# A change to a kernel

A Trainium2 kernel in Tile. Each change is traced through the code before it is run; then its result is given, and at the end why.

## The inputs

The reference program's inputs, by name, type and shape:

~~~text
L0_attn_a_x: float32 [4, 512, 128]
L0_attn_a_W: float32 [400, 128]
L0_attn_b_Wi: float32 [128, 128]
L0_attn_b_Wf: float32 [128, 128]
L0_attn_b_Wg: float32 [128, 128]
L0_attn_b_conv_i: float32 [128, 4]
L0_attn_b_conv_f: float32 [128, 4]
L0_attn_b_g_norm_weight: float32 [128]
L0_attn_b_Wo: float32 [128, 128]
L0_ffn_gate_w: float32 [8, 128]
L0_ffn_expert_bias: float32 [8]
L0_ffn_w1: float32 [8, 128, 352]
L0_ffn_w2: float32 [8, 352, 128]
L0_ffn_w3: float32 [8, 128, 352]
~~~

## The kernel

This version passes the check below. Parts that the changes do not touch are left out, as marked.

~~~python
from contextlib import ExitStack
import concourse.bass as bass
import concourse.tile as tile
from concourse import mybir
from concourse.masks import make_identity
from concourse._compat import with_exitstack
FP = mybir.dt.float32
BF = mybir.dt.bfloat16
I32 = mybir.dt.int32
AF = mybir.ActivationFunctionType
ALU = mybir.AluOpType
AX = mybir.AxisListType
PSUM = bass.MemoryType.PSUM
P = 128
LN_EPS = 1e-5
ATT_EPS = 1e-7
RMS_EPS = 1e-5
NEG = -1.0e30
LOW = -3.0e38
ET = mybir.EngineType
BIAS = {"PE": 0.0, "DVE": 0.15, "ACT": 0.0, "POOL": 0.0, "SP": 0.0}
class Val:
    def __init__(self, kind, tile=None):
        self.kind, self.t = kind, tile
        self.users, self.end, self.slot = 0, 0.0, None
        self.parts = {}
class Op:
    def __init__(self, engs, fn, vals, pri, late, size, table):
        self.engs, self.fn, self.vals, self.pri, self.late = engs, fn, vals, pri, late
        self.size, self.table = size, table
        self.preds, self.succs, self.waits = set(), [], 0
        self.ready, self.fin, self.eng = 0.0, 0.0, None
class Plan:
    HOP = 0.2
    LULL, PART, FILL = 0.6, 0.7, 0.22
    def __init__(self, slots, pairs):
        self.free = {k: [[0.0, t] for t in ts] for k, ts in slots.items()}
        self.pairs = [[0.0, 0.0, t] for t in pairs]
        self.ops = []
        self.table = "ln"
        self.sent = 0
        self.log, self.fills = [], []
    def op(self, engs, fn, r=(), w=(), pri=0.0, late=None, after=(), hold=(), size=0.0,
           table=None):
        vals = list(hold)
        for v in hold:
            v.users += 1
        o = Op(dict(engs), fn, vals, pri, late, size, table)
        o.preds.update(after)
        for how, items in ((0, r), (1, w)):
            for it in items:
                v, part = it if isinstance(it, tuple) else (it, None)
                if v not in vals:
                    vals.append(v)
                    v.users += 1
                hit = v.parts if part is None else [p for p in (part, None) if p in v.parts]
                for p in hit:
                    o.preds.update(v.parts[p][0])
                    if how:
                        o.preds.update(v.parts[p][1])
        for how, items in ((0, r), (1, w)):
            for it in items:
                v, part = it if isinstance(it, tuple) else (it, None)
                if how:
                    if part is None:
                        v.parts = {}
                    v.parts[part] = ([o], [])
                else:
                    if part is None and v.parts:
                        for p in v.parts:
                            v.parts[p][1].append(o)
                    else:
                        v.parts.setdefault(part, ([], []))[1].append(o)
        o.preds.discard(o)
        self.ops.append(o)
        return o
    def room(self, v):
        if v.kind == "b1":
            got = [
                (max(p[h], 0.0), p[1 - h] is not None, i, h)
                for i, p in enumerate(self.pairs) for h in range(2) if p[h] is not None
            ]
        elif v.kind == "b2":
            got = [
                (max(p[0], p[1]), False, i, 0)
                for i, p in enumerate(self.pairs) if p[0] is not None and p[1] is not None
            ]
        else:
            got = [(s[0], False, i, 0) for i, s in enumerate(self.free[v.kind]) if s[0] is not None]
        return got
    def pick(self, v, t):
        got = self.room(v)
        return min((max(a, t), sib, a, i, h) for a, sib, i, h in got)
    def take(self, v, t):
        at, _, _, i, h = self.pick(v, t)
        if v.kind == "b1":
            v.t = self.pairs[i][2][:, h, :]
            self.pairs[i][h] = None
        elif v.kind == "b2":
            v.t = self.pairs[i][2]
            self.pairs[i][0] = self.pairs[i][1] = None
        else:
            v.t = self.free[v.kind][i][1]
            self.free[v.kind][i][0] = None
        v.slot = (i, h)
    def give(self, v):
        i, h = v.slot
        if v.kind == "b1":
            self.pairs[i][h] = v.end
        elif v.kind == "b2":
            self.pairs[i][0] = self.pairs[i][1] = v.end
        else:
            self.free[v.kind][i][0] = v.end
    def run(self):
        for o in self.ops:
            o.waits = len(o.preds)
            for p in o.preds:
                p.succs.append(o)
        ready = sorted((o for o in self.ops if not o.waits), key=lambda o: o.pri)
        clock = {"PE": 0.0, "DVE": 2.1, "ACT": 3.6, "POOL": 0.0, "SP": 0.0}
        left = len(self.ops)
        moved = 0.0
        while left:
            best = self.choose(ready, clock, True) or self.choose(ready, clock, False)
            assert best, [(o.pri, [v.kind for v in o.vals if v.kind and v.slot is None]) for o in ready]
            start, o, e = best
            ready.remove(o)
            if e == "PE":
                self.lull(clock[e], start)
            for v in o.vals:
                if v.kind and v.slot is None:
                    self.take(v, start)
            o.eng = e
            clock[e] = start + o.engs[e]
            if o.table and self.table not in o.table:
                clock[e] += 1.3
                self.table = o.table[0]
            o.fin = clock[e] + (self.HOP if o.late is None else o.late)
            if o.late is not None and e in ("SP", "ACT"):
                moved = max(moved, clock[e]) + o.size
                o.fin = moved + o.late
            o.fn({"PE": self.nc.tensor, "DVE": self.nc.vector, "ACT": self.nc.scalar,
                  "POOL": self.nc.gpsimd, "SP": self.nc.sync}[e])
            if e == "POOL":
                self.sent = max(0, self.sent - 1)
            self.log.append((start, clock[e], e, o))
            left -= 1
            for v in o.vals:
                v.users -= 1
                v.end = max(v.end, o.fin)
                if v.kind and not v.users:
                    self.give(v)
            for s in o.succs:
                s.waits -= 1
                s.ready = max(s.ready, clock[e] if s.engs.keys() == {e} and o.late is None else o.fin)
                if not s.waits:
                    k = 0
                    while k < len(ready) and ready[k].pri <= s.pri:
                        k += 1
                    ready.insert(k, s)
    def lull(self, t0, t1):
        n = int(((t1 - t0) * self.PART - 0.1) / self.FILL)
        free = [(p[h], i, h) for i, p in enumerate(self.pairs) for h in range(2)
                if p[h] is not None and p[h] <= t0 + 0.1]
        if t1 - t0 < self.LULL or n < 1 or t0 < 2.5 or not free:
            return
        _, i, h = min(free)
        for _ in range(n):
            self.nc.tensor.matmul(self.pairs[i][2][:, h, 0 : self.idle.shape[1]], self.idle, self.idle,
                                  start=True, stop=True)
        self.pairs[i][h] = t0 + n * self.FILL
        self.fills.append((t0, t1, n))
    def choose(self, ready, clock, keep):
        now = min(clock.values())
        kept = set()
        cand = {e: [] for e in clock}
        for o in ready:
            at = o.ready
            need = [v for v in o.vals if v.kind and v.slot is None]
            ok = True
            if need:
                groups = {"ps" if v.kind in ("b1", "b2") else v.kind for v in need}
                if groups & kept:
                    continue
                for v in need:
                    if not self.room(v):
                        ok = False
                alike = [[v for v in need if v.kind == c] for c in {v.kind for v in need}]
                alike = [vs for vs in alike if len(vs) > 1]
                if ok and any(len(self.room(vs[0])) < len(vs) for vs in alike):
                    ok = False
                if not ok:
                    if keep and at <= now + 2.0:
                        kept |= groups
                    continue
                for vs in alike:
                    at = max(at, sorted(a for a, _, _, _ in self.room(vs[0]))[len(vs) - 1])
                for v in need:
                    at = max(at, self.pick(v, at)[0])
            e = min(o.engs, key=lambda e: max(clock[e], at) + o.engs[e] + BIAS[e])
            cand[e].append((max(clock[e], at), o))
        best = None
        for e, cs in cand.items():
            if not cs:
                continue
            first = min(s for s, _ in cs)
            for s, o in cs:
                if s <= first + 0.15:
                    if best is None or s < best[0]:
                        best = (s, o, e)
                    break
        return best
@with_exitstack
def block_pass(
    ctx: ExitStack,
    tc: tile.TileContext,
    most: int,
    over,
    x: bass.AP,
    W: bass.AP,
    Wi: bass.AP,
    Wf: bass.AP,
    Wg: bass.AP,
    conv_i: bass.AP,
    conv_f: bass.AP,
    g_norm: bass.AP,
    Wo: bass.AP,
# ... lines 228 to 233 left out
):
    nc = tc.nc
    B, T, C = x.shape
    NB = T // P
    NH = W.shape[0] - 3 * C
    HS = C // NH
    HV = HS + 1
    NG = NH // 4
    NE, _, HID = w1.shape
    CK = conv_i.shape[1]
    PAD = CK - 1
    FCH = [(f, min(P, HID - f)) for f in range(0, HID, P)]
    NF_ = len(FCH)
    HT = B // 2 * NB
    ALL = (2 * HT * P + NE * (P - 1)) // P
    NS = min(most, ALL)
    tagn = "all" if over is None else ""
    WE = 2 * HID + NF_ * C
    GR = 4
    RW = C + 1
    NROW = 2 * HT * P
    FIRST, PER = 12, 1
    assert T == 4 * P and C == P and HS == 8 and NH == 16
    const = ctx.enter_context(tc.tile_pool(name="const", bufs=1))
    psum = ctx.enter_context(tc.tile_pool(name="psum", bufs=1, space=PSUM))
    def tile_of(shape, nm, dt=FP):
        return const.tile(shape, dt, tag=nm, name=nm)
    def many(nm, n, shape, dt=FP):
        return [tile_of(shape, f"{nm}{k}", dt) for k in range(n)]
    banks = psum.tile([P, 8, T], FP, tag="ps", name="ps")
# ... lines 264 to 267 left out
    gst = [tile_of([P, 2, 4, T], f"gst{k}", BF) for k in range(2)]
    HP, W3 = P // 2, 3 * P
    padt = many("pd", 4, [P, PAD + T])
    xkt = many("xk", 4, [P, NB, RW])
    plan = Plan(
        {
            "k2": many("k2_", 12, [P, T]),
            "k1": many("k1_", 5, [P, 2 * P]),
            "k4": many("k4_", 6, [P, 2 * T]),
            "dec": many("dec", 4, [P, 2 * W3]),
            "v": vt, "vs": vst, "vo": ot, "gs": gst, "pad": padt,
            "ab": many("ab", 3, [P, P]),
# ... lines 280 to 296 left out
    )
    plan.nc = nc
    op = plan.op
    def fixed(shape, nm, dt=FP):
        return Val(None, tile_of(shape, nm, dt))
    def new(kind):
        return Val(kind)
    def ve(n, ps=False):
        return 0.14 + n * (0.00104 if ps else 0.0009)
    def act(n):
        return 0.16 + n * 0.00084
    def pool(n):
        return 0.3 + n * 0.0019
    def either(n):
        return {"DVE": ve(n, True), "ACT": act(n)}
    def flex(n):
        return {"DVE": ve(n) + 0.1, "POOL": pool(n)}
    def pe(n, passes=2):
        return passes * (0.03 + n * 0.0008)
    def pb(n):
        return 0.03 + n * 0.0006
    def copy(e, dst, src):
        if e is nc.scalar:
            e.copy(dst, src)
        else:
            e.tensor_copy(dst, src)
    def fours(t):
        return t.rearrange("p (n c) -> p n c", n=NB)
# ... lines 325 to 342 left out
    mhalf, aeps = fixed([P, 1], "mhalf"), fixed([P, 1], "aeps")
# ... lines 344 to 348 left out
    plan.idle = ones.t
    def sp(fn, r=(), w=(), pri=0.0, late=2.2, after=(), cost=0.5, size=0.1, q="SP"):
        return op({q: cost}, fn, r, w, pri, late, after, size=size)
    PRE, LATER, INIT = -5000.0, -4000.0, -2500.0
# ... lines 353 to 361 left out
    def pl(fn, r=(), w=(), pri=PRE, n=128):
        return op({"POOL": pool(n)}, fn, r, w, pri)
# ... lines 364 to 372 left out
    op({"DVE": ve(P)}, lambda e: e.tensor_scalar(negm.t, upto.t, -NEG, NEG, ALU.mult, ALU.add),
       r=[upto], w=[negm], pri=INIT)
    op({"DVE": 0.35}, lambda e: e.tensor_copy(
        negd.t[:, 0 : 2 * P].rearrange("p (n c) -> p n c", c=HP),
        negm.t[:, HP:P].unsqueeze(1).to_broadcast([P, 4, HP])), r=[negm], w=[(negd, 2)], pri=INIT)
    for h in range(2):
        op({"DVE": 0.22}, lambda e, rows=slice(h * HP, (h + 1) * HP): e.tensor_copy(
            negd.t[rows, 2 * P : W3].rearrange("p (n c) -> p n c", c=HP),
            negm.t[rows, rows].unsqueeze(1).to_broadcast([HP, 2, HP])), r=[negm], w=[(negd, h)], pri=INIT)
    op({"DVE": ve(P)}, lambda e: e.tensor_copy(identb.t, ident.t), r=[ident], w=[identb], pri=INIT)
    op({"DVE": ve(P)}, lambda e: e.tensor_reduce(
        hsel.t, ident.t.rearrange("p (j g d) -> p g j d", g=NG, d=HS), AX.XY, ALU.add),
       r=[ident], w=[hsel], pri=INIT)
# ... lines 386 to 397 left out
    op({"DVE": ve(P)}, lambda e: e.tensor_tensor(upto_b.t, upto.t, ident.t, ALU.subtract),
       r=[upto, ident], w=[upto_b], pri=-600.0)
# ... lines 400 to 405 left out
    def initial(mark):
        for k, t in enumerate(vt):
            op({"POOL": 1.2}, lambda e, t=t: (
                e.memset(t, 0.0), e.memset(t[:, :, :, 0::2, HS:HV], 1.0)),
               w=[slots_v[k]], pri=INIT + 20 * k, after=mark)
        for k, t in enumerate(vst):
            op({"POOL": 0.9}, lambda e, t=t: (
                e.memset(t, 0.0), e.memset(t[0:HP, 0::2, :, 0::2, HS:HV], 1.0),
                e.memset(t[HP:P, 1::2, :, 0::2, HS:HV], 1.0)),
               w=[slots_v[14 + k]], pri=INIT + 20 * k, after=mark)
        for k, t in enumerate(ot):
            op({"POOL": 1.3}, lambda e, t=t: e.memset(t, 0.0), w=[slots_v[2 + k]],
               pri=INIT + 1 + 20 * k, after=mark)
        for k, t in enumerate(gst):
# ... lines 420 to 429 left out
    ] + [e.transpose(fours(pw.t)[:, 3, :NH], fours(wnat.t)[:NH, 3, :], ident.t[:NH, :NH])],
       r=[wnat, ident], w=[pw], pri=PRE)
    op({"ACT": act(400)}, lambda e: (
        e.copy(wT.t[:, 0:3, :], fours(pw.t)[:, 0:3, :]), e.copy(wT.t[:, 3, :NH], fours(pw.t)[:, 3, :NH])
    ), r=[pw], w=[wT], pri=PRE)
    def later(mark):
# ... lines 436 to 448 left out
        def piece(fn, r, w, size, pri):
            big.append(sp(fn, r=r, w=w, pri=pri, size=size, after=a + big[-1:]))
        def cleared(k):
            n = (NS + 2) // 3
            for c in range(0, NS, n):
                m = min(n, NS - c)
                piece(lambda e, c=c, m=m, k=k: e.dma_start(
                    out=xg[k].t[c * P : (c + m) * P].rearrange("(n p) c -> p n c", p=P),
                    in_=zero.t.unsqueeze(1).to_broadcast([P, m, RW])),
                    [zero], [(xg[k], c)], 2.5, LATER + 10 + k)
# ... lines 459 to 474 left out
        op({"DVE": 0.2}, lambda e: e.tensor_copy(gT.t, pw2.t[:, 0:NE]), r=[pw2], w=[gT], pri=LATER)
        op({"DVE": 0.2}, lambda e: e.tensor_scalar(gn2.t, gn.t, -0.5, None, ALU.mult),
           r=[gn], w=[gn2], pri=LATER)
        dg = new("k2")
        op({"POOL": pool(T)}, lambda e: e.tensor_tensor(
            dg.t.rearrange("p (k c) -> p k c", k=CK),
            ident.t.unsqueeze(1).to_broadcast([P, CK, C]),
# ... lines 482 to 484 left out
        op({"PE": pe(T)}, lambda e: e.matmul(pc.t, ones.t, dg.t, start=True, stop=True),
           r=[ones, dg], w=[pc], pri=-600.0)
        op({"DVE": ve(T, True)}, lambda e: e.tensor_tensor(
            wfk.t, pc.t.rearrange("p (k c) -> p k c", k=CK),
            hw.t[:, 1, :].unsqueeze(1).to_broadcast([P, CK, C]), ALU.mult),
           r=[pc, hw], w=[wfk], pri=-600.0)
    def normed(b, dst, part, pri, start=()):
# ... lines 492 to 496 left out
        op({"DVE": 0.3}, lambda e: [e.bn_aggr(st.t[:, n, 6:8], st.t[:, n, 0:6]) for n in range(NB)],
           r=[st], w=[st], pri=pri)
        op({"POOL": 1.4}, lambda e: (
            e.tensor_scalar(st.t[:, :, 8], st.t[:, :, 7], LN_EPS, None, ALU.add),
            e.tensor_tensor(st.t[:, :, 9], st.t[:, :, 8], mhalf.t[:, 0:1].to_broadcast([P, NB]), ALU.pow),
        ), r=[st, mhalf], w=[st], pri=pri)
        op({"DVE": 0.2}, lambda e: e.scalar_tensor_tensor(
            st.t[:, :, 8], st.t[:, :, 6], -1.0, st.t[:, :, 9], ALU.mult, ALU.mult), r=[st], w=[(st, "b")], pri=pri)
        last = None
        for n in range(NB):
            to = lambda n=n: dst.t[:, part * T + n * P : part * T + (n + 1) * P]
            last = op({"DVE": 0.32, "ACT": 0.4}, lambda e, n=n, to=to: (
                e.activation(to(), xb.t[:, n, :], AF.Identity, scale=st.t[:, n, 9:10], bias=st.t[:, n, 8:9])
                if e is nc.scalar else
                e.tensor_scalar(to(), xb.t[:, n, :], st.t[:, n, 9:10], st.t[:, n, 8:9], ALU.mult, ALU.add)),
               r=[st, xb], w=[(dst, part * NB + n)], pri=pri)
        return last
    def turned(src, part, dst, at, pri):
        ps = new("b1")
        op({"PE": 0.46}, lambda e: [
            e.transpose(ps.t[:, n * P : (n + 1) * P],
                        src.t[:, part * T + n * P : part * T + (n + 1) * P], ident.t)
            for n in range(NB)
        ], r=[(src, part * NB + n) for n in range(NB)] + [ident], w=[ps], pri=pri, hold=[dst])
        op(either(T), lambda e: copy(e, dst.t[:, at : at + T], ps.t), r=[ps], w=[(dst, part)], pri=pri)
    pairs = [(i, j) for j in range(NB - 1) for i in range(j + 1, NB)]
    NF = NB - 1
    n0, n1, n2 = NB * NH, NF * NH, (NF - 1) * NH
    made = {}
    lns, exps, tanhs, silus = [], [], [], []
    done = {}
    def gates(b, pri):
        for n in (4 * (b - 2) + 3,):
            start = [done[n]] if n in done else []
        xn, xnT = new("k2"), new("k2")
        made_norm = normed(b, xn, 0, pri, start)
        if b == 0:
            initial([made_norm])
        turned(xn, 0, xnT, 0, pri)
        pp = new("b2")
        qT, kf, lq, v, vs = new("k2"), new("k2"), new("lq"), new("v"), new("vs")
        op({"PE": 2 * pe(T)}, lambda e: [
            e.matmul(pp.t[:, w, :], wT.t[:, w, :], xnT.t, start=True, stop=True) for w in range(2)
        ], r=[wT, xnT], w=[pp], pri=pri, hold=[qT, kf])
        pr = new("b2")
        wg = wT.t.rearrange("p k c -> p (k c)")[:, 2 * P : 3 * P + NH]
        p4 = lambda: pr.t.rearrange("p k (u c) -> p (k u) c", u=2)
        op({"PE": 1.05}, lambda e: [
            e.matmul(p4()[:, n, 0 : P + NH], xnT.t[:, n * P : (n + 1) * P], wg, start=True, stop=True)
            for n in range(NB)
        ], r=[wT, xnT], w=[pr], pri=pri, hold=[lq, v])
        op(either(T), lambda e: copy(e, qT.t, pp.t[:, 0, :]), r=[pp], w=[qT], pri=pri)
        op(either(T), lambda e: copy(e, kf.t, pp.t[:, 1, :]), r=[pp], w=[kf], pri=pri)
        r4 = lambda: p4()[:, :, P : P + NH]
        lo = lambda: lq.t[:, 0, :].rearrange("p (n h) -> p n h", n=NB)
        ng = lambda: lq.t[:, 1, :].rearrange("p (n h) -> p n h", n=NB)
        op({"DVE": 0.45}, lambda e: (
            e.tensor_scalar(lo(), r4(), 0.0, None, ALU.min),
            e.scalar_tensor_tensor(ng(), lo(), 2.0, r4(), ALU.mult, ALU.subtract),
        ), r=[pr], w=[lq], pri=pri)
        lns.append(op({"ACT": 0.6}, lambda e: (
            e.activation(lq.t[:, 1, :], lq.t[:, 1, :], AF.Exp),
            e.activation(lq.t[:, 1, :], lq.t[:, 1, :], AF.Ln, bias=ones.t[:, 0:1]),
        ), r=[lq, ones], w=[lq], pri=pri))
        for n in range(NB):
            op(either(P), lambda e, n=n: copy(
                e, v.t[:, n, :, 0::2, 0:HS],
                p4()[:, n, 0:P].rearrange("p (m e d) -> p m e d", e=2, d=HS)),
               r=[pr] + slots_v[0:2], w=[(v, n)], pri=pri)
        for n in range(NB):
            at = slice(n % 2 * HP, n % 2 * HP + HP)
            op({"DVE": 0.27} if n % 2 else either(P), lambda e, n=n, at=at: copy(
                e, vs.t[at, n, :, 0::2, 0:HS],
                p4()[0:HP, n, 0:P].rearrange("p (m e d) -> p m e d", e=2, d=HS)),
               r=[pr] + slots_v[14:16], w=[(vs, n)], pri=pri)
        op({"DVE": 0.2}, lambda e: e.tensor_tensor(
            lq.t[:, 0, :], lq.t[:, 0, :], lq.t[:, 1, :], ALU.subtract), r=[lq], w=[lq], pri=pri)
# ... lines 574 to 595 left out
        ], r=[G3, identb], w=[p3], pri=pri, hold=[GT])
        op(either(3 * P), lambda e: copy(e, GT.t, p3v()), r=[p3], w=[GT], pri=pri)
        gd = Val(None, tc.dram_tile([NB * NH, 3, P], BF, name=f"gd{tagn}{b}"))
        sp(lambda e: e.dma_start(out=gd.t, in_=GT.t), r=[GT], w=[gd], pri=pri)
# ... lines 600 to 610 left out
        for k, (i, j) in enumerate(pairs):
            near = i == j + 1
            by = NF + j if near else 2 * NF + i - 2
            op({"POOL": 0.5, "DVE": 0.3}, lambda e, k=k, j=j, near=near, by=by: e.tensor_tensor(
                o.t[:, k, :, 0::2, :],
                v.t[:, j, :, 0::2, :] if near else o.t[:, k - 1, :, 0::2, :],
                a4()[:, by, :, :].unsqueeze(3).to_broadcast([P, NH // 2, 2, HV]), ALU.mult),
               r=[ab] + ([(v, j)] if near else [(o, k - 1)]) + slots_v[2:4], w=[(o, k)], pri=pri + 0.2)
        made[b] = (qT, kf, v, vs, o, ab, gs)
        return mark
    NEAR = [(n * P, P, n * P + HP, 0, n * HP) for n in range(NB)]
    NEAR += [(n * P, HP, n * P, n % 2 * HP, 2 * P + n // 2 * HP) for n in range(NB)]
    ROUND = (
        [(s0, sn, t0, HP, p0, c) for s0, sn, t0, p0, c in NEAR] + [(2 * P, P, W3, P, 0, W3)],
        [(0, P, P, W3, 0, 0), (P, P, 2 * P, P, 0, W3)],
    )
    AT = {(1, 0): (1, 0), (2, 0): (1, P), (3, 0): (1, 2 * P), (2, 1): (1, W3), (3, 2): (0, W3), (3, 1): (2, 0)}
    accs = {}
    def attend(b, g, pri):
        qT, kf, v, vs, o, ab, gs = made[b]
        m, ev = g // 2, g % 2
        n_ = 4 * b + g
        start = [done[n_ - 2]] if n_ > 1 else []
        kT = new("k2")
        op({"POOL": 1.56, "DVE": 0.42}, lambda e: e.tensor_scalar(
            kT.t, kf.t, hsel.t[:, g : g + 1], None, ALU.mult), r=[kf, hsel], w=[kT], pri=pri - 1.0, after=start)
        dec = [new("dec") for _ in range(2)]
        tiles = {}
        def square(rnd, pa, n):
            op({"ACT": act(n) + 0.13}, lambda e: e.activation(pa.t, pa.t, AF.Square, bias=aeps.t),
               r=[pa, aeps], w=[(pa, "o"), (pa, "d")], pri=pri - 0.55 + 0.2 * rnd)
        def decay(half):
            pd = new("b2")
            def go(e):
                for k in range(2):
                    e.matmul(pd.t[:, k, 0:W3], identb.t, negd.t, start=True, stop=False)
                for s0, sn, t0, p0, c in NEAR:
                    for k in range(2):
                        r = 32 * (2 * half + k)
                        e.matmul(pd.t[p0 : p0 + sn, k, c : c + HP], gs.t[r : r + 6, 0, g, s0 : s0 + sn],
                                 gs.t[r : r + 6, 1, g, t0 : t0 + HP], start=False, stop=(c == 2 * P + HP))
                for k in range(2):
                    r = slice(32 * (2 * half + k), 32 * (2 * half + k) + 32)
                    e.matmul(pd.t[:, k, W3:T], kT.t[r, P : 2 * P], qT.t[r, W3:T], start=True, stop=True)
            pa = new("k1")
            tiles[2, half] = (pa, lambda: pa.t.rearrange("p (u c) -> p u c", u=2))
            op({"PE": 1.2}, go,
               r=[identb, negd, kT, qT] + [(gs, (2 * half + k, u)) for k in range(2) for u in range(2)],
               w=[pd], pri=pri - 0.4, after=start, hold=[dec[half], pa])
            exps.append(op({"ACT": act(2 * W3)}, lambda e: e.activation(
                dec[half].t.rearrange("p (k c) -> p k c", k=2), pd.t[:, :, 0:W3], AF.Exp),
               r=[pd], w=[dec[half]], pri=pri - 1.4, table=("ln", "exp")))
            op({"ACT": act(2 * P)}, lambda e: e.activation(tiles[2, half][1](), pd.t[:, :, W3:T], AF.Abs),
               r=[pd], w=[pa], pri=pri - 1.4)
            square(2, pa, 2 * P)
        def scores(rnd, pri):
            n = T
            sps = [new("b2") for _ in range(2)]
            pas = [new("k4") for _ in range(2)]
            def go(e):
                for s0, sn, t0, tn, p0, c in ROUND[rnd]:
                    for hh in range(4):
                        r = slice(32 * hh, 32 * hh + 32)
                        e.matmul(sps[hh // 2].t[p0 : p0 + sn, hh % 2, c : c + tn],
                                 kT.t[r, s0 : s0 + sn], qT.t[r, t0 : t0 + tn], start=True, stop=True)
            op({"PE": 0.95}, go, r=[kT, qT], w=sps, pri=pri, after=start, hold=pas)
            for pr in range(2):
                pa = pas[pr]
                view = lambda pa=pa: pa.t.rearrange("p (u c) -> p u c", u=2)
                tiles[rnd, pr] = (pa, view)
                op(either(2 * n), lambda e, pr=pr, view=view: (
                    e.activation(view(), sps[pr].t[:, :, 0:n], AF.Abs)
                    if e is nc.scalar else e.tensor_scalar(
                        view().bitcast(I32), sps[pr].t[:, :, 0:n].bitcast(I32), 0x7FFFFFFF, None,
                        ALU.bitwise_and)
                ), r=[sps[pr]], w=[pa], pri=pri + 0.05)
                square(rnd, pa, 2 * n)
            return n
        def fade(pr, pri):
            pa, view = tiles[0, pr]
            op({"DVE": ve(2 * W3) + 0.1, "POOL": 2.4}, lambda e: e.tensor_tensor(
                view()[:, :, 0:W3], view()[:, :, 0:W3], dec[pr].t.rearrange("p (u c) -> p u c", u=2), ALU.mult),
               r=[dec[pr], (pa, "d")], w=[(pa, "d")], pri=pri)
        if ev == 0:
            accs[b, m] = (new("b1"), new("b1"))
        od, oo = accs[b, m]
        def lanes(t, k, hh):
            return t[:, k, 2 * hh + m].rearrange("p k w -> p (k w)")[:, HV * ev : HV * ev + 2 * HV]
        def near(pri):
            jobs = [(vs, n, 2 * P + n // 2 * HP, 2 * n) for n in range(NB)] + [(v, n, n * HP, 2 * n + 1) for n in range(NB)]
            def go(e):
                for x, n, c, to in jobs:
                    for hh in range(4):
                        e.matmul(od.t[32 * hh : 32 * hh + 2 * HV, to * HP : (to + 1) * HP],
                                 lanes(x.t, n, hh), tiles[0, hh // 2][1]()[:, hh % 2, c : c + HP],
                                 start=(ev == 0 and to == 0), stop=(ev == 1), skip_group_check=True)
            return op({"PE": 1.0}, go, r=[(tiles[0, pr][0], "d") for pr in range(2)] + [v, vs], w=[od], pri=pri)
        def values(jobs, pri):
            def go(e):
                for i, j in jobs:
                    rnd, c = AT[i, j]
                    for hh in range(4):
                        e.matmul(oo.t[32 * hh : 32 * hh + 2 * HV, (i - 1) * P : i * P],
                                 lanes(o.t, pairs.index((i, j)), hh),
                                 tiles[rnd, hh // 2][1]()[:, hh % 2, c : c + P],
                                 start=(ev == 0 and (i, j) == (1, 0)),
                                 stop=(ev == 1 and j == i - 1), skip_group_check=True)
            return op({"PE": 0.26 * len(jobs)}, go, r=[(tiles[AT[j][0], pr][0], "o") for j in jobs for pr in range(2)] + [o],
                      w=[oo], pri=pri)
        decay(0)
        scores(0, pri - 0.6)
        decay(1)
        scores(1, pri - 0.4)
        for pr in range(2):
            fade(pr, pri)
        values([(1, 0), (2, 0), (3, 0), (2, 1)], pri)
        near(pri + 0.1)
        done[n_] = values([(3, 1), (3, 2)], pri + 0.2)
        if ev == 0:
            return
        pri += 0.3
        ods, oos, pt, yb = new("k2"), new("k2"), new("b2"), new("yb")
        op(either(NF * P), lambda e: copy(e, oos.t[:, 0 : NF * P], oo.t[:, 0 : NF * P]),
           r=[oo], w=[oos], pri=pri)
        op(either(T), lambda e: copy(e, ods.t, od.t), r=[od], w=[ods], pri=pri)
        p8 = lambda: pt.t.rearrange("p k (n c) -> p (k n) c", c=P)
        op({"PE": 0.35}, lambda e: [
            e.transpose(p8()[:, NB + i, :], oos.t[:, i * P : (i + 1) * P], ident.t) for i in range(NF)
        ], r=[oos, ident], w=[(pt, 1)], pri=pri, hold=[yb])
        op({"PE": 0.46}, lambda e: [
            e.transpose(p8()[:, i, :], ods.t[:, i * P : (i + 1) * P], ident.t) for i in range(NB)
        ], r=[ods, ident], w=[(pt, 0)], pri=pri, hold=[yb])
        W2 = 2 * HV
        ptv = lambda: p8().rearrange("p n (h w) -> p n h w", h=4)
        y4 = lambda: yb.t[:, 0, :].rearrange("p (n h w) -> p n h w", n=NB, h=4)
        yo = lambda: yb.t[:, 1, 0 : NF * 4 * W2].rearrange("p (n h w) -> p n h w", n=NF, h=4)
        op({"DVE": 0.35}, lambda e: e.tensor_tensor(
            yo().rearrange("p n h (e w) -> p (n h) e w", e=2),
            ptv()[:, NB : 2 * NB - 1, :, 0:W2].rearrange("p n h (e w) -> p (n h) e w", e=2),
            ab.t.rearrange("p (k h) -> p k h", h=NH)[:, 0:NF, :]
# ... lines 751 to 753 left out
        op({"DVE": 0.2}, lambda e: e.tensor_copy(y4()[:, 0], ptv()[:, 0, :, 0:W2]),
           r=[(pt, 0)], w=[(yb, 0)], pri=pri)
        op({"DVE": 0.4}, lambda e: e.tensor_tensor(
            y4()[:, 1:], ptv()[:, 1:NB, :, 0:W2], yo(), ALU.add),
           r=[(pt, 0), (yb, 1)], w=[(yb, 0)], pri=pri)
        yv = lambda: yb.t[:, 0, :].rearrange("p (k e w) -> p k e w", e=2, w=HV)
# ... lines 760 to 763 left out
        op({"DVE": 0.45}, lambda e: e.tensor_tensor(
            yv()[:, :, :, 0:HS], yv()[:, :, :, 0:HS],
            rc().unsqueeze(3).to_broadcast([P, 4 * NB, 2, HS]), ALU.mult),
           r=[(yb, 1), (yb, 0)], w=[(yb, 0)], pri=pri)
        op({"DVE": 0.65}, lambda e: e.tensor_tensor(
            xv().rearrange("p k (e d) -> p k e d", e=2), xv().rearrange("p k (e d) -> p k e d", e=2),
            yv()[:, :, :, 0:HS], ALU.add),
           r=[(yb, 0), (xs[b], m)], w=[(xs[b], m)], pri=pri)
    dummy = tile_of([P, 1], "dummy")
    def spaced(e):
        if plan.sent:
            e.memset(dummy, 0.0)
        plan.sent = 2
    def seqs(q):
        return list(range(q * B // 2, (q + 1) * B // 2))
    routed = {}
    over_v = Val(None, over and over[0])
    firsts = {}
    def route(gen, q, i, pri):
# ... lines 783 to 792 left out
        def wide(c):
            return c.unsqueeze(2).to_broadcast([P, NB, NE])
        def each(c):
            return c.unsqueeze(1).to_broadcast([P, NB, NE])
        def sm():
            return new("sm")
        def dve(fn, r, w, pri=pri, cost=0.2):
            return op({"DVE": cost}, fn, r, w, pri=pri)
        sc, mx, key, best, tmp, tk, mk, tp = (sm() for _ in range(8))
        hots, hot = new("h2"), new("hot")
        hot1, hot2 = (lambda: hots.t[:, 0]), (lambda: hots.t[:, 1])
# ... lines 804 to 807 left out
        ce = lambda v: v.t[:, 0:NE]
        dve(lambda e: e.tensor_reduce(cv(mx), g3(pl_.t), AX.X, ALU.max), [pl_], [mx])
        dve(lambda e: e.tensor_tensor(g3(sc.t), g3(pl_.t), wide(cv(mx)), ALU.subtract), [pl_, mx], [sc])
        op({"ACT": 0.27}, lambda e: e.activation(
            sc.t[:, 0 : NB * NE], sc.t[:, 0 : NB * NE], AF.Exp), r=[sc], w=[sc], pri=pri,
           table=("exp", "ln"))
        dve(lambda e: e.tensor_reduce(cv(mx), g3(sc.t), AX.X, ALU.add), [sc], [mx])
        dve(lambda e: e.reciprocal(cv(mx), cv(mx)), [mx], [mx])
        dve(lambda e: e.tensor_tensor(g3(sc.t), g3(sc.t), wide(cv(mx)), ALU.mult), [mx, sc], [sc])
        dve(lambda e: e.tensor_tensor(g3(key.t), g3(sc.t), each(bias8.t), ALU.add), [sc, bias8], [key])
        for k, h in enumerate((hot1, hot2)):
            if k:
                dve(lambda e: e.scalar_tensor_tensor(
                    g3(key.t), g3(hot1()), LOW, g3(key.t), ALU.mult, ALU.add), [(hots, 0), key], [key])
            dve(lambda e: e.tensor_reduce(cv(best), g3(key.t), AX.X, ALU.max), [key], [best])
            dve(lambda e: e.tensor_tensor(g3(tmp.t), g3(key.t), wide(cv(best)), ALU.is_equal),
                [key, best], [tmp])
            dve(lambda e: e.tensor_tensor(g3(tmp.t), g3(tmp.t), each(eidx.t), ALU.mult), [tmp, eidx], [tmp])
            dve(lambda e: e.tensor_reduce(cv(best), g3(tmp.t), AX.X, ALU.min), [tmp], [best])
            dve(lambda e, h=h: e.tensor_tensor(g3(h()), wide(cv(best)), each(eidx.t), ALU.is_equal),
                [best, eidx], [(hots, k)])
        dve(lambda e: (
            e.tensor_tensor(hot.t[:, 0:NB, :], g3(hot1()), g3(hot2()), ALU.add),
            e.memset(hot.t[:, NB, :], 0.0),
        ), [hots], [hot], cost=0.25)
        pp = new("b1")
        def ranks(e):
            hf = hot.t.rearrange("p n e -> p (n e)")
            e.matmul(pp.t[:, 0 : (NB + 1) * NE], upto_b.t, hf, start=True, stop=False)
            for mm in range(NB):
                e.matmul(
                    pp.t[:, (mm + 1) * NE : (NB + 1) * NE].rearrange("p (n e) -> p n e", e=NE), ones_b.t,
                    hot.t[:, mm, :].unsqueeze(1).to_broadcast([P, NB - mm, NE]),
                    start=False, stop=(mm == NB - 1))
# ... lines 842 to 844 left out
        dve(lambda e: e.tensor_tensor(h4(sel), both(sc.t), h4(hots), ALU.mult), [sc, hots], [sel])
        dve(lambda e: e.tensor_reduce(k2(mk), h4(sel), AX.X, ALU.add), [sel], [mk])
        for k in range(2):
            op({"ACT": 1.25, "DVE": ve(T) + 0.1}, lambda e, k=k: (
                [e.activation(xk[k].t[:, n, 0:C], xn.t[:, n * P : (n + 1) * P], AF.Copy,
                              scale=mk.t[:, k * NB + n : k * NB + n + 1]) for n in range(NB)]
# ... lines 851 to 856 left out
        def blocks(count, r):
            dve(lambda e: e.tensor_tensor(
                c3(), count().unsqueeze(2).to_broadcast([P, NE, NB]),
                kidx.t.unsqueeze(1).to_broadcast([P, NE, NB]), ALU.is_gt), [r, kidx], [cm])
            dve(lambda e: e.tensor_reduce(ce(nb), c3(), AX.X, ALU.add), [cm], [nb])
            dve(lambda e: e.tensor_tensor_scan(
                ce(end), ones.t[:, 0:NE], ce(nb), 0.0, ALU.mult, ALU.add), [ones, nb], [end])
        def owners(last, ex):
            past = new("big")
            p3 = lambda: past.t.rearrange("p (j e) -> p j e", e=NE)
            dve(lambda e: e.tensor_tensor(
                p3(), jidx.t.unsqueeze(2).to_broadcast([P, NS, NE]),
                ce(last).unsqueeze(1).to_broadcast([P, NS, NE]), ALU.is_ge), [jidx, last], [past],
                pri=pri + 2, cost=0.35)
            dve(lambda e: e.tensor_reduce(ex.t[:, 0:NS], p3(), AX.X, ALU.add), [past], [ex],
                pri=pri + 2, cost=0.35)
# ... lines 873 to 898 left out
        at, slot = new("h2"), new("sl")
# ... lines 900 to 904 left out
        def put(e, n, k):
            spaced(e)
            d = e.indirect_dma_start(
                out=xgv.t, out_offset=bass.IndirectOffsetOnAxis(ap=slot.t[:, k * NB + n : k * NB + n + 1], axis=0),
                in_=xk[k].t[:, n, :], in_offset=None)
            tc.declare_no_dep(d.ins, group=f"put_{tagn}{nm}", reason="no two tokens have the same place")
            tc.add_to_no_dep_group(f"put_{tagn}{nm}", d.ins)
            ins.append(d.ins)
# ... lines 913 to 935 left out
    def turn(gen, q, j):
        n = FIRST + j // PER
        return [done[min(n, B * NG - 1)]] if (gen, q) == (1, 0) else []
    def experts(gen, q, pri):
# ... lines 940 to 946 left out
        for u in range((NS + GR - 1) // GR):
# ... lines 948 to 950 left out
            def load(e, xb=xb, u=u, n=n):
                ld = e.dma_start(
                    out=xb.t[:, 0:n, :],
                    in_=xgv.t[u * GR * P : (u * GR + n) * P, :].rearrange("(n p) c -> p n c", p=P))
                for i in pins:
                    tc.add_manual_dep(
                        ld.ins, i.name,
                        mybir.DependencyInfo(mybir.DependencyClass.Sync, mybir.DependencyReason.DATA),
                        reason="every row is in its place")
# ... lines 960 to 966 left out
            for k in range(n):
# ... lines 968 to 970 left out
                    def load_regs(e, j=j):
                        m = min(2, NS - j)
                        _, vals = nc.values_load_multi_w_load_instructions(
                            offs.t[0:1, j : j + m], engines=[ET.PE], min_val=0,
                            max_val=(NE - 1) * WE, skip_runtime_bounds_check_because=why)
                        for d in range(m):
                            regs[j + d] = nc.s_assert_within(
                                vals[d], 0, (NE - 1) * WE, skip_runtime_bounds_check_because=why)
# ... lines 979 to 991 left out
                    op({"DVE": ve(HID, True)}, lambda e, ph=ph, th=th, sl=sl: e.scalar_tensor_tensor(
                        sl.t[:, 0:HID], th.t[:, 0:HID], 1.0, ph.t[:, 0, 0:HID], ALU.add, ALU.mult),
                       r=[th, ph], w=[sl], pri=pj)
# ... lines 995 to 998 left out
                op({"DVE": ve(HID, True) + 0.03}, lambda e, ph=ph, sl=sl, h=h: e.tensor_tensor(
                    h.t[:, 0:HID], sl.t[:, 0:HID], ph.t[:, 1, 0:HID], ALU.mult),
                   r=[sl, ph], w=[h], pri=pj)
                op({"PE": 0.34}, lambda e, h=h, hp=hp: [
                    e.transpose(hp.t[0:fn, f0 : f0 + P], h.t[:, f0 : f0 + fn], ident.t) for f0, fn in FCH
                ], r=[h, ident], w=[hp], pri=pj - 0.3, hold=[hT, y])
                op(either(NF_ * P), lambda e, hp=hp, hT=hT: copy(
                    e, hT.t[:, 0 : NF_ * P], hp.t[:, 0 : NF_ * P]), r=[hp], w=[hT], pri=pj - 0.3)
                seconds.append(op({"PE": 0.68}, lambda e, j=j, hp=hp, hT=hT: [
                    e.matmul(hp.t[:, NF_ * P : NF_ * P + C], hT.t[0:fn, kk * P : (kk + 1) * P],
                             wf[0:fn, bass.ds(regs[j] + 2 * HID + kk * C, C)],
                             start=(kk == 0), stop=(kk == NF_ - 1)) for kk, (f0, fn) in enumerate(FCH)
                ], r=[hT, we], w=[hp], pri=pj - 0.3))
                half = 0.5 if early else 1.0
                op({"ACT": 0.27, "DVE": ve(C, True)}, lambda e, hp=hp, y=y, half=half: (
                    e.activation(y.t, hp.t[:, NF_ * P : NF_ * P + C], AF.Copy, scale=half)
                    if e is nc.scalar else
                    e.tensor_scalar(y.t, hp.t[:, NF_ * P : NF_ * P + C], half, None, ALU.mult)
                ), r=[hp], w=[y], pri=pj - 0.3)
                def scatter(e, k=k, xb=xb, y=y):
                    spaced(e)
                    d = e.indirect_dma_start(
                        out=ygv.t, out_offset=bass.IndirectOffsetOnAxis(
                            ap=xb.t[:, k, C : C + 1].bitcast(I32), axis=0),
                        in_=y.t, in_offset=None, bounds_check=NROW - 1, oob_is_err=False)
                    tc.declare_no_dep(d.ins, group=f"row_{tagn}{nm}", reason="no two results have the same row")
                    tc.add_to_no_dep_group(f"row_{tagn}{nm}", d.ins)
                    sins.append(d.ins)
                scat.append(op({"POOL": 1.05}, scatter, r=[y, xb], pri=pj - 0.3, late=2.3))
        sent[gen, q] = (scat, sins)
    def combine(gen, q, i, pri, store):
        scat, sins = sent[gen, q]
        ygv, b = yg[2 * (gen - 1) + q], seqs(q)[i]
        for k in range(2):
            yk = new("k2")
            def load(e, k=k, yk=yk):
                r0 = k * HT * P + i * T
                ld = e.dma_start(
                    out=fours(yk.t), in_=ygv.t[r0 : r0 + T, :].rearrange("(n p) c -> p n c", p=P))
                for s in sins:
                    tc.add_manual_dep(
                        ld.ins, s.name,
                        mybir.DependencyInfo(mybir.DependencyClass.Sync, mybir.DependencyReason.DATA),
                        reason="every result is in its row")
            sp(load, r=[ygv], w=[yk], pri=pri, after=scat, size=1.3, q="ACT" if store and k else "SP")
            op(flex(T) if store else {"DVE": ve(T)}, lambda e, yk=yk: e.tensor_tensor(xs[b].t, xs[b].t, fours(yk.t), ALU.add),
               r=[yk, xs[b]], w=[xs[b]], pri=pri)
        if store:
            sp(lambda e: e.dma_start(out=out[b].rearrange("(n p) c -> p n c", p=P), in_=xs[b].t),
               r=[xs[b]], pri=pri, q="ACT" if i else "SP")
    def hgrn(b, pri):
        xn, xnT = new("k2"), new("pad")
# ... lines 1051 to 1060 left out
        op({"PE": pe(T)}, lambda e: e.matmul(pg.t, hw.t[:, 2, :], xnT.t[:, PAD:], start=True, stop=True),
           r=[(hw, 2), xnT], w=[pg], pri=pri, hold=[sg])
        op(either(T), lambda e: (
            e.activation(acc.t, pi.t, AF.Copy, scale=cw.t[:, 0, PAD:CK]) if e is nc.scalar else
            e.tensor_scalar(acc.t, pi.t, cw.t[:, 0, PAD:CK], None, ALU.mult)),
           r=[pi, cw], w=[acc], pri=pri)
        for k in range(PAD - 1, -1, -1):
            op({"DVE": 0.75}, lambda e, k=k: e.scalar_tensor_tensor(
                acc.t[:, PAD - k : T], pi.t[:, 0 : T - PAD + k], cw.t[:, 0, k : k + 1], acc.t[:, PAD - k : T],
                ALU.mult, ALU.add), r=[pi, cw, acc], w=[acc], pri=pri)
        op({"ACT": act(T)}, lambda e: e.activation(ft.t, pf.t, AF.Tanh, scale=0.5),
           r=[pf], w=[ft], pri=pri, table=("silu", "exp"))
        silus.append(op({"ACT": act(T)}, lambda e: e.activation(u.t, acc.t, AF.Silu),
                        r=[acc], w=[u], pri=pri, table=("silu",)))
        op({"ACT": act(T), "DVE": ve(T)}, lambda e: (
            e.activation(fg.t, ft.t, AF.Copy, scale=0.5, bias=0.5) if e is nc.scalar else
            e.tensor_scalar(fg.t, ft.t, 0.5, 0.5, ALU.mult, ALU.add)), r=[ft], w=[fg], pri=pri)
        op({"DVE": ve(T)}, lambda e: e.scalar_tensor_tensor(
            u.t, ft.t, -1.0, u.t, ALU.add, ALU.mult), r=[ft, u], w=[u], pri=pri)
        op({"DVE": 1.1}, lambda e: e.tensor_tensor_scan(o.t, fg.t, u.t, 0.0, ALU.mult, ALU.add),
           r=[fg, u], w=[o], pri=pri)
        silus.append(op({"ACT": act(T)}, lambda e: e.activation(sg.t, pg.t, AF.Silu),
                        r=[pg], w=[sg], pri=pri + 1, table=("silu",)))
        op({"ACT": act(T)}, lambda e: e.activation(o2.t, o.t, AF.Square), r=[o], w=[o2], pri=pri)
        op({"DVE": ve(T)}, lambda e: e.scalar_tensor_tensor(
            sg.t, o.t, gn2.t, sg.t, ALU.mult, ALU.mult), r=[o, gn2, sg], w=[sg], pri=pri)
        pss, pq, rr = new("b1"), new("b1"), new("st")
# ... lines 1088 to 1097 left out
        op({"DVE": 0.2}, lambda e: e.tensor_scalar(
            rv(0), pss.t[:, 0:NB], 1.0 / (4 * C), RMS_EPS, ALU.mult, ALU.add), r=[pss], w=[rr], pri=pri)
        op({"POOL": 1.1}, lambda e: e.tensor_tensor(
            rv(1), rv(0), mhalf.t[:, 0:1].to_broadcast([P, NB]), ALU.pow), r=[rr, mhalf], w=[rr], pri=pri)
        for n in range(NB):
            op({"DVE": ve(P, True)}, lambda e, n=n: e.scalar_tensor_tensor(
                xs[b].t[:, n, :], pq.t[:, cols(n)], rv(1)[:, n : n + 1], xs[b].t[:, n, :],
                ALU.mult, ALU.add), r=[pq, rr, (xs[b], None) if n == 0 else (xs[b], ("n", n))],
               w=[(xs[b], None) if n == 0 else (xs[b], ("n", n))], pri=pri)
    if over is not None:
        op({"DVE": 0.1}, lambda e: e.memset(over[0], 0.0), w=[over_v], pri=INIT)
    with tc.manual_schedule():
        nc.scalar.preload_act_table_set("natural_log_exp_and_others")
        nc.gpsimd.memset(ones.t, 1.0)
        for t in pairs_ps:
            nc.vector.memset(t[:, 0, :], 0.0)
            nc.scalar.activation(
                t[:, 1, :], ones.t[:, 0:1].to_broadcast([P, T]), AF.Copy, scale=0.0)
        mark = gates(0, -3000.0)
        later(mark)
        CH = (-1000.0, -500.0)
        for b in range(B):
            if b:
                gates(b, 4.0 * b - 4.0)
            for g in range(NG):
                attend(b, g, 4.0 * b + g)
            route(1, b // 2, b % 2, CH[b // 2] + 6 - b % 2)
        for gen in (1, 2):
            for q in range(2):
                experts(gen, q, 100.0 * (2 * gen + q))
                for i in range(2):
                    combine(gen, q, i, CH[q] + i, gen == 2)
                    if gen == 1:
                        hgrn(seqs(q)[i], CH[q] + i)
                        route(2, q, i, CH[q] + (1.0 if i == 0 else 5.0))
        for o in tanhs:
            o.preds.update(lns)
        for o in silus:
            o.preds.update(exps)
        if over is not None:
            op({"DVE": 0.2}, lambda e: e.tensor_scalar(over[1], over[0], float(NS), None, ALU.is_gt),
               r=[over_v], w=[over_v], pri=1000.0)
        plan.run()
def kernel_body(tc, *aps):
    nc = tc.nc
    with tc.tile_pool(name="over", bufs=1) as pool:
        over = [pool.tile([P, 1], dt, tag=nm, name=nm) for nm, dt in (("over", FP), ("redo", I32))]
        block_pass(tc, 20, over, *aps)
        redo = nc.values_load(over[1][0:1, 0:1], min_val=0, max_val=1,
                              skip_runtime_bounds_check_because="the flag is 0 or 1")
        with tc.If(redo > 0):
            block_pass(tc, 23, None, *aps)
_INS = [
    "L0_attn_a_x", "L0_attn_a_W", "L0_attn_b_Wi", "L0_attn_b_Wf", "L0_attn_b_Wg",
    "L0_attn_b_conv_i", "L0_attn_b_conv_f", "L0_attn_b_g_norm_weight", "L0_attn_b_Wo",
    "L0_ffn_gate_w", "L0_ffn_expert_bias", "L0_ffn_w1", "L0_ffn_w2", "L0_ffn_w3",
]
_OUTS = [((4, 512, 128), "float32")]
def kernel(**inputs):
# ... lines 1157 to 1163 left out
    for name in _INS:
        a = _np.ascontiguousarray(inputs[name])
        arrays[f"in_{name}_dram"] = a
        args.append(nc.dram_tensor(f"in_{name}_dram", a.shape, _mybir.dt.from_np(a.dtype), kind="ExternalInput").ap())
    for i, (shape, dtype) in enumerate(_OUTS):
        dt = _mybir.dt.from_np(_np.dtype(dtype))
        args.append(nc.dram_tensor(f"out_{i}_dram", shape, dt, kind="ExternalOutput").ap())
    with _tile.TileContext(nc) as tc:
        kernel_body(tc, *args)
    r = _run(nc, [arrays], core_ids=[0])
    got = tuple(r.results[0][f"out_{i}_dram"] for i in range(len(_OUTS)))
    return got[0]
~~~

## The check

Each version is built for the chip and then run in the instruction-level simulator with its race detector on. The run must end, and the outputs must be finite and agree with the reference within bounds. A version can fail by a data race, a semaphore race, a deadlock, NaN or inf, wrong values, a read of memory that it has not written, or a refusal by the build. The simulator fills memory that was never written with NaN and refuses most reads of bytes that still belong to an earlier tile. Tile gives a tile its slot at its first write; tiles of one tag take their slots in the order in which the code first writes them, while other ready work may be reordered; a deadlock over slots is found when the kernel is built.

## Change 1, to the kernel above

~~~diff
--- before.py
+++ after.py
@@ -636,9 +636,11 @@
             kT.t, kf.t, hsel.t[:, g : g + 1], None, ALU.mult), r=[kf, hsel], w=[kT], pri=pri - 1.0, after=start)
         dec = [new("dec") for _ in range(2)]
         tiles = {}
-        def square(rnd, pa, n):
-            op({"ACT": act(n) + 0.13}, lambda e: e.activation(pa.t, pa.t, AF.Square, bias=aeps.t),
-               r=[pa, aeps], w=[(pa, "o"), (pa, "d")], pri=pri - 0.55 + 0.2 * rnd)
+        def square(rnd, pr, n):
+            pa, view = tiles[rnd, pr]
+            at = lambda: view()[:, :, W3:T] if rnd == 0 else view()
+            op({"ACT": act(n) + 0.13}, lambda e: e.activation(at(), at(), AF.Square, bias=aeps.t),
+               r=[(pa, "o"), aeps], w=[(pa, "o")], pri=pri - 0.55 + 0.2 * rnd)
         def decay(half):
             pd = new("b2")
             def go(e):
@@ -662,7 +664,7 @@
                r=[pd], w=[dec[half]], pri=pri - 1.4, table=("ln", "exp")))
             op({"ACT": act(2 * P)}, lambda e: e.activation(tiles[2, half][1](), pd.t[:, :, W3:T], AF.Abs),
                r=[pd], w=[pa], pri=pri - 1.4)
-            square(2, pa, 2 * P)
+            square(2, half, 2 * P)
         def scores(rnd, pri):
             n = T
             sps = [new("b2") for _ in range(2)]
@@ -684,13 +686,15 @@
                         view().bitcast(I32), sps[pr].t[:, :, 0:n].bitcast(I32), 0x7FFFFFFF, None,
                         ALU.bitwise_and)
                 ), r=[sps[pr]], w=[pa], pri=pri + 0.05)
-                square(rnd, pa, 2 * n)
+                square(rnd, pr, 2 * n if rnd else 2 * P)
             return n
         def fade(pr, pri):
             pa, view = tiles[0, pr]
-            op({"DVE": ve(2 * W3) + 0.1, "POOL": 2.4}, lambda e: e.tensor_tensor(
-                view()[:, :, 0:W3], view()[:, :, 0:W3], dec[pr].t.rearrange("p (u c) -> p u c", u=2), ALU.mult),
-               r=[dec[pr], (pa, "d")], w=[(pa, "d")], pri=pri)
+            dv = lambda: dec[pr].t.rearrange("p (u c) -> p u c", u=2)
+            for to in range(2):
+                op({"DVE": ve(2 * W3) + 0.1, "POOL": 2.5}, lambda e, to=to: e.scalar_tensor_tensor(
+                    (dv, view)[to]()[:, :, 0:W3], view()[:, :, 0:W3], ATT_EPS, dv(), ALU.add, ALU.mult),
+                   r=[dec[pr], (pa, "d")], w=[(pa, "d") if to else dec[pr]], pri=pri)
         if ev == 0:
             accs[b, m] = (new("b1"), new("b1"))
         od, oo = accs[b, m]
~~~

### Trace

1. The diff, hunk by hunk.
   - `square(rnd, pr, n)`: looks the tile up in `tiles[rnd, pr]`. Round 0 now touches only columns W3:T = 384:512 of each of the two 512-column halves. It declares part "o" only, where before it declared "o" and "d".
   - `decay`: the call becomes `square(2, half, 2 * P)`, on a k1 tile of [128, 256].
   - `scores`: the call becomes `square(rnd, pr, 2 * n if rnd else 2 * P)`, on k4 tiles of [128, 1024].
   - `fade`: one `tensor_tensor` becomes two `scalar_tensor_tensor` ops, each on DVE or POOL. The first writes the `dec` tile [128, 768]; the second writes columns 0:384 of both halves of the k4 tile. No pool, tag, shape or PSUM bank changes.

2. Is `tiles[rnd, pr]` set before `square` reads it at call time? In `decay`, `tiles[2, half] = (pa, lambda: ...)` precedes the call. In `scores`, `tiles[rnd, pr] = (pa, view)` precedes it in the same trip. Keys (2,0), (0,0), (0,1), (2,1), (1,0), (1,1) are each filled first. The k1 `view` lambda closes over `decay`'s own `pa`, and each `decay(half)` call has its own frame. The k4 `view` binds `pa=pa`. `at` closes over locals of `square`. Every name resolves to the right tile when `plan.run()` calls `fn` later.

3. Does the arithmetic still give the same weights? Old: a = (|s| + eps)^2 on all 1024 columns, then columns 0:W3 of each half times dec. New, to=0: `(dv, view)[0]` is `dv`, so dec becomes (|s| + eps) * dec. New, to=1: the output is `view`, (|s| + eps) * dec', which equals (|s| + eps)^2 * dec. For |s| = 3 and dec = 0.5 the old result is 4.5; the new dec' is 1.5 and the result is 4.5. A masked decay has dec = exp(-1e30) = 0, so both stages give 0. The line setting `aeps` is left out; if it is ATT_EPS as the name implies, the diagonal part keeps the same 1e-7. The accuracy difference is rounding only.

4. Do the regions cover every column once? Round 0, half u: columns 0:384 pass through fade, 384:512 through `square`. `near` reads c = n*64 (0, 64, 128, 192) and 256 + n//2*64 (256, 320), each 64 wide, so up to 384. `AT[3, 2] = (0, W3)` reads 384:512. Rounds 1 and 2 use `view()` whole, which the readers (1,0), (1,128), (1,256), (1,384), (2,0) need squared. No column is unsquared or squared twice.

5. Does the plan order square after Abs? The Abs op writes `w=[pa]`, giving `parts = {None: ([abs], [])}`. `square` reads `(pa, "o")`: `hit` holds None, so abs becomes a predecessor. The write then sets `parts["o"] = ([square], [])`. `values` reads `(tile, "o")` and hits "o" and None, so it follows square and abs. For rounds 1 and 2 part "d" no longer exists, but `near` names only `tiles[0, pr]`, and `values` names only "o".

6. Does the first fade op follow Abs and the exponential? On `(pa, "d")`, hit = [None] and the predecessor is abs. On `dec[pr]`, the exponential wrote part None, so it is a predecessor as reader and as writer. The read leaves `parts["d"] = ([], [fade0])`; `dec` becomes `{None: ([fade0], [])}`. Second op: the read of `dec[pr]` gives fade0; `(pa, "d")` as written item adds the readers, fade0 again. Then `parts["d"] = ([fade1], [])`. `near` reads "d" and gets fade1 for pr = 0 and 1.

7. Can fade and square run at once on one k4 tile and race? ACT reads and writes 384:512 and 896:1024; fade touches 0:384 and 512:896. The bytes are disjoint. The real semaphores come from access-pattern tracking in the order the plan emits, and that order respects step 6. Both fade ops on DVE form a read-after-write through dec; the Trainium skill, on VectorE, says the pipeline drain does not make this safe and a semaphore is needed. Here both instructions name the same `dv()` bytes, so the tracked dependency supplies it. If fade0 runs on POOL and fade1 on DVE, it is an ordinary cross-engine dependency. Both on POOL stay within the same partitions, so each Q7 core reads what it wrote itself, and the tracked wait is there too.

8. Is the in-place write sound? to=0: out and in1 are the identical pattern, no shift. to=1: out and in0 are identical. Both are [P, 2, 384], as is `dv()`. Each element is read at the address where it is then written.

9. Can a slot be handed on early? `users` of a dec Val: the PE op by `hold`, exp, fade0, fade1 = 4; it was 3. `give` runs at users == 0, after fade1. The k4 tile is counted by scores hold, abs, square, fade0, fade1, near and values. The next owner's first write comes after all of these in emission order.

10. Could `plan.run` now stop at `assert best`? Neither fade op nor `square` needs a new slot: both Vals are placed by earlier `hold`s. The added op holds nothing the old one did not. Fade also loses its wait on square, which only frees it earlier. The gates `start = [done[n_ - 2]]` are unchanged. The schedule shifts, so the greedy slot choice is not proved, but no new circular holding appears.

11. Are the operands legal? Everything is fp32 in SBUF, starting at partition 0, so the two inputs share a quadrant and no PSUM reaches POOL. On DVE the form is already used, with an immediate scalar, as in `sl` and `u`. On POOL the printed code issues `tensor_tensor`, `tensor_scalar`, `memset` and `indirect_dma_start`, never `scalar_tensor_tensor`. With costs 0.93 and 2.5, POOL is chosen whenever DVE lies about 1.4 ahead, so some of the 64 fade ops probably land there. Does the build take it? The Trainium skill does not say which engines accept this instruction. Nothing printed refutes it, and the question stays open as a build risk only.

12. ACT tables: `Square` passes no `table`, as before. With n = 256 its cost is shorter and no load is added.

13. Weighing. Names, columns, part ordering, slot lifetimes and algebra all close. The riskiest new access is the in-place write of `dec[pr]`, closed by `w=[(pa, "d") if to else dec[pr]]` with fade1's read of `dec[pr]`. The remaining doubt is a build refusal of `scalar_tensor_tensor` on POOL, with a stuck greedy plan far behind. The expectation is that the version passes.

Verdict before the run: it passes the check (chance of passing: 68 in 100).

### Result

The version was refused by the build.

~~~text
ValueError: I-965: Engine Pool is invalid for TensorScalarPtr instruction. Must be DVE. A scalar_tensor_tensor runs only on the Vector engine (DVE), and the compiler refuses the program. Use nc.vector.scalar_tensor_tensor
  line 1149, in kernel_body: block_pass(tc, 20, over, *aps)
  line 1144, in block_pass: plan.run()
  line 142, in run: o.fn({"PE": self.nc.tensor, "DVE": self.nc.vector, "ACT": self.nc.scalar,
  line 695, in <lambda>: op({"DVE": ve(2 * W3) + 0.1, "POOL": 2.5}, lambda e, to=to: e.scalar_tensor_tensor(
~~~

## Trying a fix

Step 11 left this point open. The message's Pool and line 695 are the fade op's `"POOL": 2.5` choice, which reached `e.scalar_tensor_tensor`, a DVE-only instruction. The repair offers both stages DVE alone; every other printed use of the instruction already does.

~~~diff
--- before.py
+++ after.py
@@ -693,5 +693,5 @@
             dv = lambda: dec[pr].t.rearrange("p (u c) -> p u c", u=2)
             for to in range(2):
-                op({"DVE": ve(2 * W3) + 0.1, "POOL": 2.5}, lambda e, to=to: e.scalar_tensor_tensor(
+                op({"DVE": ve(2 * W3) + 0.1}, lambda e, to=to: e.scalar_tensor_tensor(
                     (dv, view)[to]()[:, :, 0:W3], view()[:, :, 0:W3], ATT_EPS, dv(), ALU.add, ALU.mult),
                    r=[dec[pr], (pa, "d")], w=[(pa, "d") if to else dec[pr]], pri=pri)
~~~

With one entry in `engs`, `choose` can hand both fade stages only to `nc.vector`, so Pool never receives the instruction. Operands, parts and slot counts stay as they were. The new risk is the greedy plan: all 64 stages now load the DVE clock, the order of slot takes shifts, and `assert best` could fail. No fade stage takes a slot itself, so that risk is small; a value or scheduling fault hidden by the refusal weighs about as much. Chance of passing: 84 in 100.

The patched version passed the check.

The pass confirms that the build accepts both fade stages on DVE and that the schedule completes; the patched version was not run on a chip. The patch cures the fault and keeps the split and the smaller `square`. It gives up the Pool choice for fades. A branch on the engine in the lambda, with `tensor_scalar` and `tensor_tensor` on Pool and a separate place for the sum in the first stage, could keep that choice; no run tested it.

## Why change 1 failed

The deciding rule comes from the build's message: this instruction is for the Vector engine alone, so an op that carries it may not offer Pool unless its lambda branches on the engine and issues other instructions there. Before the change, `fade` also offered both engines, but its body was one `tensor_tensor`, which the passing kernel could place on either. Swapping the body without narrowing the engine list removed that protection.

On a chip. The build refuses this version, so no program exists and nothing reaches a chip.

The trace in hindsight. Step 11 went wrong. It saw that printed POOL ops never issue `scalar_tensor_tensor` and that some fades "probably land there". It then wrote "Nothing printed refutes it" and left the point as "a build risk only". Step 13 forecast a pass over that open question.

The printed code gave a strong hint, though not the rule itself. In `normed`, a POOL op does `tensor_scalar` and `tensor_tensor`, and the `scalar_tensor_tensor` on the same `st` tile follows as a separate `{"DVE": 0.2}` op. In `hgrn` and `experts` every such op is DVE only, while engine choice with POOL is offered to `tensor_tensor` and `tensor_scalar`.

Step 7's two cases that put a fade on POOL cannot be built. Step 9's 4 users of a `dec` Val and step 11's threshold of about 1.4 hold, as do its 64 ops, counted for one `block_pass`.

To carry over. When a change swaps the instruction inside an op that a scheduler may place on several engines, check the new instruction against every engine in the op's list. A `scalar_tensor_tensor` may be offered to DVE only.
